# A change to a kernel

A Trainium2 kernel in raw Bass. Each change is traced through the code before it is run; then its result is given, and at the end why.

## The inputs

From the reference program:

~~~python
kernel_name = 'mk_gnn_preln_d4_gnn_r32_d9e126'
~~~

The reference program's inputs, by name, type and shape:

~~~text
x: float32 [3125, 16]
src: int32 [100000]
dst: int32 [100000]
edge_attr_16: float32 [100000, 16]
edge_type_8: int32 [100000]
edge_weight: float32 [100000]
L0_gnn_edge_emb: float32 [8, 256]
L0_gnn_w_ih: float32 [48, 16]
L0_gnn_w_hh: float32 [48, 16]
L0_gnn_b_ih: float32 [48]
L0_gnn_b_hh: float32 [48]
L1_gnn_W_msg: float32 [16, 256]
L1_gnn_b_msg: float32 [256]
L1_gnn_W_attn: float32 [16, 256]
L1_gnn_b_attn: float32 [256]
L2_gnn_w0: float32 [16, 128]
L2_gnn_b0: float32 [128]
L2_gnn_w1: float32 [128, 128]
L2_gnn_b1: float32 [128]
L2_gnn_w2: float32 [128, 128]
L2_gnn_b2: float32 [128]
L2_gnn_w3: float32 [128, 16]
L2_gnn_b3: float32 [16]
L3_gnn_W1: float32 [64, 32]
L3_gnn_b1: float32 [64]
L3_gnn_W2: float32 [16, 64]
L3_gnn_b2: float32 [16]
~~~

## The kernel

This version passes the check below. Parts that the changes do not touch are left out, as marked.

~~~python
from contextlib import ExitStack
import concourse.bass as bass
from concourse import mybir
ALU = mybir.AluOpType
ACT = mybir.ActivationFunctionType
AX = mybir.AxisListType
F32 = mybir.dt.float32
I32 = mybir.dt.int32
BF16 = mybir.dt.bfloat16
FP16 = mybir.dt.float16
P = 128
N, E, D = 3125, 100000, 16
# ... lines 13 to 20 stand in the diff
SLOTS = NT * P
IT = NT // (2 * TB)
ONE, FIELDS, REC = 16, 17, 24
WGT, SRC, TIX, LO, SRCC, KEY, LOE, NF = range(8)
K17 = D + 1
# ... lines 26 to 28 left out
KP = len(PARTS) * K17
BT = 8
NT2 = -(-(E // P + NB * NB) // (2 * BT)) * 2 * BT
# ... lines 32 to 38 left out
def makers(nc, ctx, stage):
    def sb(name, shape, dt=F32):
        return ctx.enter_context(nc.sbuf_tensor(f"{stage}_{name}", shape, dt))
    def ps(name, shape, dt=F32):
        return ctx.enter_context(nc.psum_tensor(f"{stage}_{name}", shape, dt))
    def sem(name):
        made = nc.alloc_semaphore(f"{stage}_{name}")
        ctx.callback(PAST.append, made)
        return made
# ... lines 48 to 53 left out
        pass
def record_keys(nc, a, m):
    with ExitStack() as ctx:
        sb, ps, sem = makers(nc, ctx, "rec")
        dst_i, src_i, typ_i, tmp_i = (sb(n, [EP, EC], I32) for n in ("dst_i", "src_i", "typ_i", "tmp_i"))
# ... lines 59 to 66 stand in the diff
        hole = sb("hole", [P, 32 * REC])
# ... lines 68 to 86 stand in the diff
            sp.wait_ge(hole_s, 6)
            whole = m.slots.rearrange("(p c n) k -> p c (n k)", p=P, n=32)
            sp.dma_start(whole, hole[:, None, :].to_broadcast([P, NT // 32, 32 * REC])).then_inc(holes_s, 16)
            sp.dma_start(m.slots2[0:SLOTS2, :].rearrange("(p c n) k -> p c (n k)", p=P, n=64),
                         hole2[:, :, :].rearrange("p n k -> p (n k)")[:, None, :].to_broadcast([P, NT2 // 64, 128])).then_inc(holes_s, 16)
# ... lines 92 to 94 left out
        def _(pool):
            pool.iota(m.iota_row[:, :], pattern=[[1, P]], base=0, channel_multiplier=0,
                      allow_small_or_imprecise_dtypes=True).then_inc(consts, 1)
            pool.iota(m.iota_col[:, :], pattern=[[0, 1]], base=0, channel_multiplier=1,
                      allow_small_or_imprecise_dtypes=True).then_inc(consts, 1)
            pool.iota(m.iota_tiles[:, :], pattern=[[1, NT]], base=0, channel_multiplier=0,
                      allow_small_or_imprecise_dtypes=True).then_inc(consts, 1)
# ... lines 102 to 107 stand in the diff
            nc.vector.tensor_scalar(m.above[:, :], m.iota_row[:, :], m.iota_col[:, 0:1], None, ALU.is_gt).then_inc(keys, 1)
            hv = hole[:, :].rearrange("p (n k) -> p n k", k=REC)
            nc.vector.memset(hole[:, :], 0.0).then_inc(hole_s, 1)
            dve.wait_ge(hole_s, 1)
            nc.vector.memset(hv[:, :, FIELDS + LO], -1.0).then_inc(hole_s, 1)
            nc.vector.memset(hv[:, :, FIELDS + KEY], -1.0).then_inc(hole_s, 1)
# ... lines 114 to 120 stand in the diff
            dve.wait_ge(mid, 2)
            nc.vector.tensor_copy(m.hi_f[:, :], tmp_i[:, :]).then_inc(keys, 1)
            nc.vector.tensor_copy(m.lo_f[:, :], tmp2_i[:, :]).then_inc(mid, 1)
            dve.wait_ge(mid, 3)
            dve.wait_ge(keys, 5)
            nc.vector.tensor_copy(edges[:, :, FIELDS + LO], m.lo_f[:, :]).then_inc(rec, 1)
            nc.vector.tensor_copy(edges[:, :, FIELDS + KEY], m.key_f[:, :]).then_inc(rec, 1)
            nc.vector.tensor_copy(edges[:, :, FIELDS + SRC], src_i[:, :]).then_inc(rec, 1)
            nc.vector.tensor_scalar(edges[:, :, FIELDS + SRCC], src_i[:, :], -float(CENTRE), None, ALU.add).then_inc(rec, 1)
            nc.vector.scalar_tensor_tensor(edges[:, :, FIELDS + TIX], src_i[:, :], 8.0, typ_i[:, :], ALU.mult, ALU.add).then_inc(rec, 1)
# ... lines 131 to 140 stand in the diff
            for k, what in enumerate((m.key_f, m.hi_f)):
                for half in range(2):
# ... lines 143 to 165 stand in the diff
        counted, step, mm = sem("counted"), sem("step"), sem("mm")
        block = ctx.enter_context(nc.Block())
        def column(t, s):
            return t[:, :].rearrange("p (j s) -> p j s", j=NS)[:, :, bass.ds(s, 1)]
# ... lines 170 to 177 stand in the diff
            with dve.Fori(0, SC // 2) as i:
                for h in range(2):
                    dve.wait_ge(used_d[h], i + 1)
                    one_hots(nc.vector, hot_lo, hot_hi, m.lo_f, m.hi_f, 2 * i + h, h).then_inc(hot_d[h], 1)
            dve.wait_ge(counted, 1)
            nc.vector.tensor_copy(cnt[:, :, :], by_dst[:, :].rearrange("p (j l) -> p j l", j=NS)).then_inc(step, 1)
            dve.wait_ge(step, 2)
            nc.vector.tensor_reduce(tot[:, :], cnt[:, :, :].rearrange("p j l -> p l j"), AX.X, ALU.add).then_inc(step, 1)
            dve.wait_ge(step, 3)
            nc.vector.tensor_tensor_scan(incl[:, :], one[:, :], tot[:, :], 0.0, ALU.mult, ALU.add).then_inc(step, 1)
            nc.vector.memset(m.blk_hot[:, :], 0.0).then_inc(step, 1)
            dve.wait_ge(step, 5)
            nc.vector.tensor_scalar(tiles_i[:, 0:1], incl[:, P - 1:P], float(2 * P - 1), None, ALU.add).then_inc(step, 1)
            dve.wait_ge(step, 6)
            nc.vector.tensor_single_scalar(tiles_i[:, 1:2], tiles_i[:, 0:1], 8, ALU.logical_shift_right).then_inc(step, 1)
# ... lines 193 to 216 stand in the diff
        @block.tensor
        def _(pe):
            clear(nc, m, by_dst[:, :])
            for h in range(2):
                pe.sem_inc(used_d[h], 1)
            with pe.Fori(0, SC // 2) as i:
                for h in range(2):
                    pe.wait_ge(hot_d[h], i + 1)
                    for j in range(NS):
                        last = nc.tensor.matmul(by_dst[:, j * P:(j + 1) * P], hot_hi[:, h, j, :], hot_lo[:, h, j, :],
                                                start=False, stop=True, skip_group_check=True)
                    last.then_inc(used_d[h], 1)
            for h in range(2):
# ... lines 230 to 250 stand in the diff
        row_i = sb("row_i", [EP, 2, NS], I32)
        staged = sb("staged", [EP, 2, NS, REC])
        row_in, row_used = pair("row_in"), pair("row_used")
        hots, looked, counted = pair("hots"), pair("looked"), pair("counted")
        state, at_row, rec_in, sent = pair("state"), pair("at_row"), pair("rec_in"), pair("sent")
        chain, seeded, loads = sem("chain"), sem("seeded"), sem("loads")
        edges = m.edges[:, :].rearrange("p (j s k) -> p j s k", j=NS, k=REC)
        key_rows = m.key_rows.rearrange("(j s) p -> s j p", j=NS)
        hi_rows = m.hi_rows.rearrange("(j s) p -> s j p", j=NS)
        turns = SC // 2
        block = ctx.enter_context(nc.Block())
        def column(t, s):
            return t[:, :].rearrange("p (j s) -> p j s", j=NS)[:, :, bass.ds(s, 1)]
        @block.sync
        def _(sp):
            with sp.Fori(0, turns) as i:
# ... lines 267 to 273 stand in the diff
                dve.sem_inc(row_used[h], 1)
            def one_hots(i, h):
                s = 2 * i + h
# ... lines 277 to 286 stand in the diff
                for j in range(NS):
                    last = nc.vector.scalar_tensor_tensor(same[:, j, :], key_row[:, h, j, :], m.key_f[:, bass.ds(s + j * SC, 1)],
                                                          m.below[0:EP, 0:EP], ALU.is_equal, ALU.mult,
                                                          accum_out=local[:, j:j + 1])
                last.then_inc(row_used[h], 1)
                dve.wait_ge(looked[h], i + 1)
                nc.vector.tensor_tensor(picked[:, :, :], found[h][:, :, :], hot_lo[:, h], ALU.mult).then_inc(chain, 1)
                dve.wait_ge(chain, 4 * s + 1)
                nc.vector.tensor_reduce(base[:, :], picked[:, :, :], AX.X, ALU.add).then_inc(chain, 1)
                dve.wait_ge(chain, 4 * s + 2)
                dve.wait_ge(row_used[h], i + 2)
                nc.vector.tensor_tensor(pos[:, 0, :], base[:, :], local[:, :], ALU.add).then_inc(chain, 1)
                dve.wait_ge(chain, 4 * s + 3)
# ... lines 300 to 306 stand in the diff
            with dve.Fori(0, turns - 1) as i:
                for h in range(2):
                    one_hots(i + h, 1 - h)
                    place(i, h)
            one_hots(turns - 1, 1)
            for h in range(2):
                place(turns - 1, h)
        @block.scalar
        def _(act):
            act.wait_ge(seeded, 1)
            with act.Fori(0, turns) as i:
                for h in range(2):
# ... lines 319 to 330 stand in the diff
                for h in range(2):
                    pe.wait_ge(hots[h], i + 1)
                    pe.wait_ge(state[h], i + 1)
                    for j in range(NS):
                        last = nc.tensor.matmul(found[h][:, j, :], hot_hi_t[:, h, j, :], next_sb[:, h, j * P:(j + 1) * P],
                                                start=True, stop=True, skip_group_check=True)
                    last.then_inc(looked[h], 1)
                    for j in range(NS):
                        last = nc.tensor.matmul(next_ps[:, j * P:(j + 1) * P], hot_hi[:, h, j, :], hot_lo[:, h, j, :],
                                                start=False, stop=True, skip_group_check=True)
                    last.then_inc(counted[h], 1)
        @block.gpsimd
# ... lines 343 to 359 stand in the diff
        zeroed, loaded, marks, step, all_in, spread = sem("zeroed"), sem("loaded"), sem("marks"), sem("step"), sem("all_in"), sem("spread")
        w_all, w_part = sb("w_all", [K17, 512]), sb("w_part", [K17, 3, 512], BF16)
        chan, row_i, row_f = sb("chan", [3 * D, 256]), sb("row_i", [3 * D, 1], I32), sb("row_f", [3 * D, 1])
        block = ctx.enter_context(nc.Block())
        @block.vector
        def _(dve):
# ... lines 366 to 369 left out
            nc.vector.tensor_single_scalar(row_i[:, :], row_i[:, :], D - 1, ALU.bitwise_and).then_inc(step, 1)
            dve.wait_ge(step, 1)
            nc.vector.tensor_copy(row_f[:, :], row_i[:, :]).then_inc(step, 1)
            dve.wait_ge(step, 2)
            nc.vector.tensor_scalar(m.widen[:, :], chan[:, :], row_f[:, 0:1], None, ALU.is_equal).then_inc(step, 1)
# ... lines 375 to 383 left out
        def _(pool):
            pool.iota(chan[:, :], pattern=[[1, D], [0, D]], base=0, channel_multiplier=0,
                      allow_small_or_imprecise_dtypes=True).then_inc(marks, 1)
            pool.iota(row_i[:, :], pattern=[[0, 1]], base=0, channel_multiplier=1).then_inc(marks, 1)
        @block.sync
        def _(sp):
            sp.wait_ge(zeroed, 4)
            n = 0
            def load(dst, src):
                nonlocal n
                n += 1
                sp.dma_start(dst, src).then_inc(loaded, 16)
            with nc.allow_non_contiguous_dma(reason="small weights, turned while they load"):
# ... lines 397 to 400 left out
                for dst, w, b, halves in ((m.gru_i, "L0_gnn_w_ih", "L0_gnn_b_ih", ((0, 3 * D, 0),)),
# ... lines 402 to 420 left out
            sp.sem_inc(all_in, 1)
# ... lines 422 to 425 left out
def bucket_table(nc, m):
    with ExitStack() as ctx:
        sb, ps, sem = makers(nc, ctx, "bt")
        iota, past = sb("iota", [NB, NT2]), sb("past", [NB, 2, NT2], BF16)
# ... lines 430 to 433 left out
        iota_s, mark_s, past_s, used, step, saved, row_in, ended = map(sem, names)
# ... lines 435 to 440 left out
        def _(sp):
# ... lines 442 to 444 left out
            sp.dma_start(row[:, :], m.ends_dram[None, :]).then_inc(row_in, 16)
        @block.vector
        def _(dve):
# ... lines 448 to 453 left out
            for s in range(NB):
                if s >= 2:
                    dve.wait_ge(used, s - 1)
                nc.vector.tensor_scalar(past[:, s % 2, :], iota[:, :], m.ends[:, s:s + 1], None, ALU.is_ge).then_inc(past_s, 1)
            dve.wait_ge(row_in, 16)
# ... lines 459 to 465 left out
            nc.vector.tensor_scalar(slot_i[:, :], slot_ps[:, 0:NT2], float((NB - 1) * (WIDTH_SLOTS + 1)), None, ALU.min).then_inc(step, 1)
# ... lines 467 to 482 left out
def adjacency(nc, m):
    total = NT2 // BT
    with ExitStack() as ctx:
        sb, ps, sem = makers(nc, ctx, "adj")
        rec, fld = sb("rec", [P, NT2, 2]), sb("fld", [P, 5, NT2])
# ... lines 488 to 494 left out
        rec_in, step, now_s, hot_s, done, evac, copied, cleared = map(sem, names)
# ... lines 496 to 498 left out
        def _(sp):
            sp.dma_start(rec[:, :, :], m.slots2[0:SLOTS2, :].rearrange("(q t) k -> q t k", q=P)).then_inc(rec_in, 16)
# ... lines 501 to 511 left out
        def _(dve):
            nc.vector.memset(zeros[:, :], 0.0).then_inc(cleared, 1)
            nc.vector.tensor_copy(iota16[:, :], m.iota_row[:, :])
            dve.wait_ge(rec_in, 16)
# ... lines 516 to 529 left out
            def turn(q, h):
                n = 2 * q + h
                wait(dve, done, (n - 1) * BT)
                nc.vector.tensor_copy(now[:, h, :, :], fld[:, :, bass.ds(n * BT, BT)]).then_inc(now_s, 1)
# ... lines 534 to 543 left out
        def _(act):
            act.wait_ge(cleared, 1)
            def strip(s):
                _, until = nc.values_load_multi_w_load_instructions(m.marks[0:1, bass.ds(s, 1), :].rearrange("o s k -> o (s k)"),
                                                                    engines=[mybir.EngineType.Activation], min_val=0, max_val=NT2)
                for k in range(GROUPS):
# ... lines 550 to 552 left out
                    nc.scalar.copy(whole[:, k, :], sums[:, k * 512:(k + 1) * 512]).then_inc(copied, 1)
                    act.wait_ge(copied, GROUPS * s + k + 1)
                    nc.scalar.copy(sums[:, k * 512:(k + 1) * 512], zeros[:, :]).then_inc(evac, 1 if k < GROUPS - 1 else 2)
# ... lines 556 to 579 left out
def normalise(nc, m, stage):
    with ExitStack() as ctx:
        sb, ps, sem = makers(nc, ctx, stage)
        mean, var, sq, eps = sb("mean", [P, NB]), sb("var", [P, NB]), sb("sq", [P, NB, D]), sb("eps", [P, 1])
        step, var_s, root_s = sem("step"), sem("var_s"), sem("root_s")
# ... lines 585 to 587 left out
        def _(dve):
# ... lines 589 to 593 left out
            nc.vector.tensor_tensor(m.h[:, :, :], m.x[:, :, :], mean[:, :, None].to_broadcast(wide), ALU.subtract).then_inc(step, 1)
# ... lines 595 to 601 left out
            nc.vector.tensor_tensor(m.h[:, :, :], m.h[:, :, :], var[:, :, None].to_broadcast(wide), ALU.mult).then_inc(step, 1)
# ... lines 603 to 608 left out
def type_table(nc, m):
    with ExitStack() as ctx:
        sb, ps, sem = makers(nc, ctx, "typ")
        turned = ps("turned", [D, NP])
        turned_s, rows_s, one = sem("turned_s"), sem("rows_s"), sem("one")
# ... lines 614 to 620 left out
        def _(act):
            act.wait_ge(one, 1)
            act.wait_ge(turned_s, 1)
            nc.scalar.copy(m.ht[0:D, :], turned[:, :]).then_inc(rows_s, 1)
        @block.vector
        def _(dve):
            nc.vector.memset(m.ht[:, :], 1.0).then_inc(one, 1)
    with ExitStack() as ctx:
        sb, ps, sem = makers(nc, ctx, "tab")
# ... lines 630 to 639 left out
        def _(act):
            act.wait_ge(made, 1)
            nc.scalar.copy(prod[:, :], table[:, :]).then_inc(out_s, 1)
# ... lines 643 to 655 left out
def clear(nc, m, ap):
    rows, cols = ap.shape
    for c in range(0, cols, 512):
        w = min(512, cols - c)
        last = nc.tensor.matmul(ap[:, c:c + w], m.zero_row[0:1, 0:rows], m.zero_row[0:1, 0:w], start=True, stop=True,
                                skip_group_check=True)
    return last
def middle(nc, m):
    part, groups, DEEP = NT // 8, NT // TB, 24
    turns, wide = NT // 32, 32 * NB
    with ExitStack() as ctx:
        sb, ps, sem = makers(nc, ctx, "mid")
        idx, ring = sb("idx", [P, NT], I32), sb("ring", [P, DEEP, TB, 2 * D])
        rec, split3 = sb("rec", [P, 2, TB, REC]), sb("split3", [P, 2, TB, KP], BF16)
        rest, out = sb("rest", [P, TB, K17]), sb("out", [KP, 2, TB * P], BF16)
        hot_d, hot_s = sb("hot_d", [P, 2, TB, P]), sb("hot_s", [P, 2, TB, P], BF16)
        src_i, hi_i, lo_i = (sb(n, [P, NT], I32) for n in ("src_i", "hi_i", "lo_i"))
        real, hi, hot, lo = sb("real", [P, NT]), sb("hi", [P, NT]), sb("hot", [P, NT, NB], BF16), sb("lo", [P, NT], BF16)
        ones, later, ones_f = sb("ones", [P, P], BF16), sb("later", [P, P], BF16), sb("ones_f", [NB, NB])
        cnt, blk_t = sb("cnt", [part, 8, NB], BF16), sb("blk_t", [part, 8, NB], BF16)
        n_sb, tiles_i, tiles = sb("n_sb", [NB, NB]), sb("tiles_i", [NB, 2, NB], I32), sb("tiles", [NB, NB])
        row_n, run, first, off = (sb(n, [NB, NB]) for n in ("row_n", "run", "first", "off"))
# ... lines 678 to 681 left out
        work, turned = ps("work", [P, 1024]), [ps("turned0", [KP, TB * P], BF16), ps("turned1", [KP, TB * P], BF16)]
        tally, small, base_ps, sums = ps("tally", [part, 512]), ps("small", [NB, 512]), ps("base_ps", [part, 512]), ps("sums", [P, 512])
# ... lines 684 to 692 left out
        rec_in, stored = [sem("rec_in0"), sem("rec_in1")], [sem("stored0"), sem("stored1")]
# ... lines 694 to 697 left out
        with ExitStack() as phase:
            seg_sb, _, _ = makers(nc, phase, "mids")
            rows, lows = seg_sb("rows", [part, 8, P]), seg_sb("lows", [part, 8, P], FP16)
# ... lines 701 to 703 left out
        slots = m.slots.rearrange("(q t) k -> q t k", q=P)
        feats = m.feat_t.rearrange("k (c n) -> c k n", n=TB * P)
# ... lines 706 to 891 left out
        def _(pe):
# ... lines 893 to 922 left out
            for c in range(8):
                for d in range(c + 1):
                    mask = later if d == c else ones
                    nc.tensor.matmul(base_ps[:, c * NB:(c + 1) * NB], mask[0:part, 0:part], cnt[:, d, :], start=d == 0, stop=False,
                                     skip_group_check=True)
                if c == 0:
# ... lines 929 to 931 left out
                    nc.tensor.matmul(small[:, 3 * NB:4 * NB], ones_f[:, :], tiles[:, :], start=True, stop=True,
                                     skip_group_check=True).then_inc(sums_s, 1)
# ... lines 934 to 963 left out
def gru(nc, m):
    with ExitStack() as ctx:
        sb, ps, sem = makers(nc, ctx, "gru")
        turned = ps("turned", [D, NP])
        mt = m.mt
        turned_s, one = sem("turned_s"), sem("one")
# ... lines 970 to 982 left out
        sb, ps, sem = makers(nc, ctx, "gat")
# ... lines 984 to 986 left out
        made, act_s, step = sem("made"), sem("act_s"), sem("step")
# ... lines 988 to 1029 left out
HB = 4
# ... lines 1031 to 1060 left out
        sb, ps, sem = makers(nc, ctx, "ar")
        row, rest = sb("row", [P, NB, W40]), sb("rest", [P, NB, D])
        step, saved = sem("step"), sem("saved")
# ... lines 1064 to 1082 left out
def segment_max(nc, m):
    with ExitStack() as ctx:
        sb, ps, sem = makers(nc, ctx, "mx")
        idx, ring = sb("idx", [P, 2, HB], I32), sb("ring", [P, 2, HB, W40])
        src_t, src_w = sb("src_t", [3 * D, 2, 512], BF16), sb("src_w", [P, 2, 512])
        feat, far, hot = sb("feat", [KP, 2, 512], BF16), sb("far", [P, 2, 512]), sb("hot", [P, 2, HB, P])
# ... lines 1089 to 1099 left out
        def _(sp):
            far_rows = m.far_row.rearrange("(c n) -> c n", n=512)
            feats = m.feat_t.rearrange("k (c n) -> k c n", n=512)
# ... lines 1103 to 1216 left out
        sb, ps, sem = makers(nc, ctx, "spt")
        step = sem("step")
# ... lines 1219 to 1228 left out
def soft_sums(nc, m):
    turns, sets = NT // 2, 3
    with ExitStack() as ctx:
        sb, ps, sem = makers(nc, ctx, "sm")
        feat, low = sb("feat", [KP, 2, 512], BF16), sb("low", [P, 2, 512], FP16)
# ... lines 1234 to 1245 left out
        def _(sp):
            low_rows = m.low_row.rearrange("(c n) -> c n", n=512)
            feats = m.feat_t.rearrange("k (c n) -> k c n", n=512)
# ... lines 1249 to 1268 left out
        def _(dve):
# ... lines 1270 to 1279 left out
            def enter(r):
                k = r % sets
                src = m.held[:, 2 * r:2 * r + 2, :][:, :, :, None].to_broadcast([P, 2, D, D])
# ... lines 1283 to 1377 left out
        sb, ps, sem = makers(nc, ctx, "att")
        none, total = sb("none", [P, NB, 256]), sb("total", [P, NB, D])
        step = sem("step")
# ... lines 1381 to 1395 left out
def convolve(nc, m, stage, layer, width):
    with ExitStack() as ctx:
        sb, ps, sem = makers(nc, ctx, stage)
# ... lines 1399 to 1410 left out
        def _(pe):
            for b in range(NB):
                nc.tensor.matmul(sums[:, b * P:(b + 1) * P], m.g[:, b, 0:width], m.twice[:, :], start=b % 4 == 0, stop=False,
                                 skip_group_check=True)
# ... lines 1415 to 1426 left out
        sb, ps, sem = makers(nc, ctx, stage)
# ... lines 1428 to 1440 left out
def project(nc, m, stage, k, width, activate):
    with ExitStack() as ctx:
        sb, ps, sem = makers(nc, ctx, stage)
# ... lines 1444 to 1451 left out
        def _(pe):
            if activate:
                pe.wait_ge(ready, 1)
            for b in range(NB):
                last = nc.tensor.matmul(out[:, b, :], m.hidden[:, b * P:(b + 1) * P], m.conv_w[k][:, :], start=True, stop=True,
                                        skip_group_check=True)
# ... lines 1458 to 1469 left out
        sb, ps, sem = makers(nc, ctx, "clo")
# ... lines 1471 to 1489 left out
        sb, ps, sem = makers(nc, ctx, "nf")
# ... lines 1491 to 1507 left out
def sheaf_rows(nc, m):
    with ExitStack() as ctx:
        sb, ps, sem = makers(nc, ctx, "shr")
        wide, rest = sb("wide", [P, NB, HW]), sb("rest", [P, NB, HW])
        filled, step, saved = sem("filled"), sem("step"), sem("saved")
        block = ctx.enter_context(nc.Block())
        @block.vector
        def _(dve):
# ... lines 1516 to 1518 left out
            nc.vector.tensor_copy(wide[:, :, D], m.dis[:, :]).then_inc(filled, 1)
            dve.wait_ge(filled, 3)
            split(nc, dve, step, wide[:, :, :], rest[:, :, :], [m.wide3[:, :, k, :] for k in range(3)])
        @block.sync
        def _(sp):
            sp.wait_ge(filled, 3)
            sp.dma_start(m.node20.rearrange("(b q) d -> q b d", q=P), wide[:, :, :]).then_inc(saved, 16)
            sp.wait_ge(saved, 16)
def sheaf_messages(nc, m):
    total = NT // TB
    with ExitStack() as ctx:
        sb, ps, sem = makers(nc, ctx, "sh")
# ... lines 1531 to 1550 left out
        def _(sp):
            low_rows = m.low_row.rearrange("(c n) -> c n", n=TB * P)
            def load(q, h):
                n = 2 * q + h
                wait(sp, hot_t_s, n - 1)
                sp.dma_start(low[:, h], low_rows[bass.ds(n, 1)].to_broadcast([P, TB * P])).then_inc(loaded[h], 16)
            batches(sp, total, 3, 1, load)
        @block.vector
        def _(dve):
            def indices(n, h):
                nc.vector.tensor_copy(idx[:, h, :], slot_field(m, n * TB, TB, SRC)).then_inc(idx_s, 1)
            def far_hots(q, h):
# ... lines 1563 to 1565 left out
                nc.vector.tensor_scalar(hot_t[:, :], low[:, h], m.iota_col[:, 0:1], None, ALU.is_equal).then_inc(hot_t_s, 1)
            def spread_hots(n, h):
                wait(dve, used, n - 1)
                nc.vector.tensor_tensor(hot[:, h], slot_field(m, n * TB, TB, LO)[:, :, None].to_broadcast([P, TB, P]),
                                        m.iota_row[:, None, :].to_broadcast([P, TB, P]), ALU.is_equal).then_inc(hot_s, 1)
# ... lines 1571 to 1633 left out
        def _(act):
            def network(n):
                act.wait_ge(et_s, n + 1)
                nc.scalar.copy(ends_t[:, :], et_ps[:, :]).then_inc(ends_t_s, 1)
                for half in range(2):
                    act.wait_ge(hp_s, 2 * n + half + 1)
                    nc.scalar.activation(hid[:, half * 512:(half + 1) * 512], hid_ps[:, half * 512:(half + 1) * 512], ACT.Relu,
                                         bias=m.mlp_b1[:, 0:1]).then_inc(hid_s, 1)
            def turn(q, h):
# ... lines 1643 to 1648 left out
                nc.scalar.copy(m.parts[:, bass.ds(n * TB, TB), :], three[:, h, :, 0, :]).then_inc(kept_s, 1)
# ... lines 1650 to 1652 left out
        def _(pe):
# ... lines 1654 to 1666 left out
            def turned_ends(n, h):
                pe.wait_ge(ends_s, n + 1)
                pe.sem_inc(m.pe_passed, 1)
# ... lines 1670 to 1676 left out
            def vectors(n, half):
                pe.wait_ge(hid_s, 2 * n + half + 1)
                if half == 0:
                    wait(pe, norm_s, n)
                for j in range(half * TB // 2, (half + 1) * TB // 2):
                    last = nc.tensor.matmul(v_ps[:, j, :], hid[:, j * P:(j + 1) * P], m.mlp2[:, :], start=True, stop=True,
                                            skip_group_check=True)
                last.then_inc(v_s, 1)
            def spread(n, h):
                pe.wait_ge(hot_s, n + 1)
                pe.wait_ge(three_s, n + 1)
                for k in range(TB // 2):
                    b = block_of(m, pe, n * TB + 2 * k)
                    for j in (2 * k, 2 * k + 1):
                        for part in range(3):
                            last = nc.tensor.matmul(sums[:, bass.ds(b * D, D)], hot[:, h, j, :],
                                                    three[:, h, j, 1, part * D:(part + 1) * D], start=False, stop=True,
                                                    skip_group_check=True)
# ... lines 1695 to 1716 left out
def to_sources(nc, m):
    with ExitStack() as outer:
        _, ps, _ = makers(nc, outer, "src")
        sums = ps("sums", [3 * D, NP])
        with ExitStack() as ctx:
# ... lines 1722 to 1731 left out
            def _(dve):
                dve.wait_ge(iota_s, 1)
                def turn(q, h):
                    t = 2 * q + h
                    wait(dve, used, t - 1)
                    nc.vector.tensor_scalar(hot[:, h, :], wide[:, :], slot_field(m, t, 1, SRCC), None, ALU.is_equal).then_inc(hot_s, 1)
                batches(dve, NT, 3, 1, turn)
            @block.scalar
            def _(act):
                def turn(q, h):
                    n = 2 * q + h
                    wait(act, used, (n - 1) * TB)
                    nc.scalar.copy(ring[:, h], m.parts[:, bass.ds(n * TB, TB), :]).then_inc(ring_s, 1)
# ... lines 1745 to 1759 left out
        with ExitStack() as ctx:
# ... lines 1761 to 1766 left out
            def _(act):
                nc.scalar.copy(total[:, :], sums[:, :]).then_inc(copied, 1)
# ... lines 1769 to 1788 left out
        sb, ps, sem = makers(nc, ctx, "fin")
# ... lines 1790 to 1805 left out
def build(nc, a, out):
# ... lines 1807 to 1810 left out
    m.key_rows, m.hi_rows = dram("key_rows", [EC, EP]), dram("hi_rows", [EC, EP])
    m.slots, m.spare = dram("slots", [SLOTS, REC]), dram("spare", [2, D])
    m.slot_keys, m.far_row, m.end_row = dram("slot_keys", [SLOTS + 2]), dram("far_row", [SLOTS]), dram("end_row", [SLOTS])
    m.feat_t = nc.dram_tensor("feat_t", [KP, SLOTS], BF16).ap()
# ... lines 1815 to 1819 left out
    m.row2_dram = nc.dram_tensor("row2_dram", [P, NT], I32).ap()
    m.dinv_dram = dram("dinv_dram", [NP])
    with ExitStack() as ctx:
        def on(scope):
            return lambda name, shape, dt=F32: scope.enter_context(nc.sbuf_tensor(name, shape, dt))
        sb = on(ctx)
        m.pool_passed, m.pe_passed = ctx.enter_context(nc.semaphore("pool_passed")), ctx.enter_context(nc.semaphore("pe_passed"))
        m.fields = sb("fields", [P, NT, NF])
        m.ident_bf, m.widen, m.w6 = sb("ident_bf", [P, P], BF16), sb("widen", [3 * D, 256], BF16), sb("w6", [KP, 512], BF16)
        m.ident, m.below, m.above = (sb(n, [P, P]) for n in ("ident", "below", "above"))
        m.iota_row, m.iota_col = sb("iota_row", [P, P]), sb("iota_col", [P, 1])
        m.zero_row = sb("zero_row", [1, 512])
        m.blk, m.pair = sb("blk", [1, NT], I32), sb("pair", [1, NT // 2], I32)
# ... lines 1833 to 1838 left out
        m.conv_w = [sb(f"conv_w{k}", list(s)) for k, s in enumerate(shapes)]
        m.conv_b = [sb(f"conv_b{k}", [s[1], 1]) for k, s in enumerate(shapes)]
        m.mlp1, m.mlp_b1, m.mlp2, m.mlp_b2 = sb("mlp1", [2 * D, P]), sb("mlp_b1", [P, 1]), sb("mlp2", [P, 2 * D]), sb("mlp_b2", [P, 2 * D])
        early = ExitStack()
        m.blk_hot = on(early)("blk_hot", [NB, NT])
        with ExitStack() as scope:
# ... lines 1845 to 1851 stand in the diff
        weights(nc, a, m)
        with ExitStack() as scope:
            rb = on(scope)
            m.ht, m.sums = rb("ht", [D + 1, NP]), rb("sums", [P, NB, 20])
# ... lines 1856 to 1858 left out
            m.mt = rb("mt", [D + 1, NP])
# ... lines 1860 to 1862 left out
        with ExitStack() as scope:
            rb = on(scope)
            m.top3, m.held = rb("top3", [P, NB, 3, 256], BF16), rb("held", [P, NT, D])
# ... lines 1866 to 1871 left out
            m.acc = rb("acc", [P, NB, 512])
# ... lines 1873 to 1875 left out
        with ExitStack() as scope:
            rb = on(scope)
            m.table, m.marks = rb("table", [1, NT2, 2], I32), rb("marks", [1, NB, 8], I32)
            bucket_table(nc, m)
            adjacency(nc, m)
        with ExitStack() as scope:
            rb = on(scope)
            m.strips, m.twice = rb("strips", [P, RING, NP]), rb("twice", [P, P])
            m.strip_in = [scope.enter_context(nc.semaphore(f"strip_in{k}")) for k in range(RING)]
            m.strip_used = scope.enter_context(nc.semaphore("strip_used"))
            m.g, m.agg, m.hidden, m.dinv_row = rb("g", [P, NB, P]), rb("agg", [P, NP]), rb("hidden", [P, NP]), rb("dinv_row", [P, NP])
            normalise(nc, m, "n2")
            node_factors(nc, m)
            convolve(nc, m, "c0", 0, D)
            dense(nc, m, "d0", 0)
            project(nc, m, "p1", 1, P, False)
# ... lines 1892 to 1897 left out
        with ExitStack() as scope:
            rb = on(scope)
# ... lines 1900 to 1920 left out
~~~

## The check

Each version is built for the chip and then run in the instruction-level simulator with its race detector on. The run must end, and the outputs must be finite and agree with the reference within bounds. A version can fail by a data race, a semaphore race, a deadlock, NaN or inf, wrong values, a read of memory that it has not written, or a refusal by the build. The simulator fills memory that was never written with NaN and refuses most reads of bytes that still belong to an earlier tile.

## Change 1, to the kernel above

~~~diff
--- before.py
+++ after.py
@@ -13,8 +13,10 @@
 NB = -(-N // P)
 NP = NB * P
 TAIL = N - (NB - 1) * P
-EP, EC = 125, 800
-NS = 4
+EP, EC = P, 784
+MAIN, REST = E // P, E % P
+NX = NB + 1
+NS = 8
 SC = EC // NS
 TB = 8
 NT = -(-2 * ((E + NB * (2 * P - 1)) // (2 * P)) // (2 * TB)) * 2 * TB
@@ -59,8 +61,8 @@
         tmp2_i = sb("tmp2_i", [EP, EC], I32)
         wgt = sb("wgt", [EP, EC])
         feat = sb("feat", [EP, EC * D // 4])
-        rows = sb("rows", [100, 2, 8, EP])
-        turned = ps("turned", [100, 2, 4, P])
+        rows = sb("rows", [SC, 2, 8, EP])
+        turned = ps("turned", [SC, 2, 4, P])
         idx_in, feat_in, feat_free = sem("idx_in"), sem("feat_in"), sem("feat_free")
         keys, mid, rec = sem("keys"), sem("mid"), sem("rec")
         turned_s, rows_s, rows_out, consts = sem("turned_s"), sem("rows_s"), sem("rows_out"), sem("consts")
@@ -68,19 +70,22 @@
         hole2 = sb("hole2", [P, 64, 2])
         holes_s, hole_s = sem("holes_s"), sem("hole_s")
         edges = m.edges[:, :].rearrange("p (c k) -> p c k", k=REC)
-        feats = a["edge_attr_16"].rearrange("(p c) d -> p (c d)", p=EP)
+        feats = a["edge_attr_16"][0:MAIN * P, :].rearrange("(p c) d -> p (c d)", p=P)
+        filled = sem("filled")
         block = ctx.enter_context(nc.Block())
         @block.sync
         def _(sp):
-            sp.dma_start(dst_i[:, :], a["dst"].rearrange("(p c) -> p c", p=EP)).then_inc(idx_in, 16)
-            sp.dma_start(src_i[:, :], a["src"].rearrange("(p c) -> p c", p=EP)).then_inc(idx_in, 16)
-            sp.dma_start(typ_i[:, :], a["edge_type_8"].rearrange("(p c) -> p c", p=EP)).then_inc(idx_in, 16)
-            sp.dma_start(wgt[:, :], a["edge_weight"].rearrange("(p c) -> p c", p=EP)).then_inc(idx_in, 16)
+            for k, (to, name) in enumerate(((dst_i, "dst"), (src_i, "src"), (typ_i, "edge_type_8"), (wgt, "edge_weight"))):
+                sp.dma_start(to[:, 0:MAIN], a[name][0:MAIN * P].rearrange("(p c) -> p c", p=P)).then_inc(idx_in, 16)
+                sp.wait_ge(filled, k + 1)
+                sp.dma_start(to[0:REST, MAIN:MAIN + 1], a[name][MAIN * P:E, None]).then_inc(idx_in, 16)
             q = EC * D // 4
             for c in range(4):
                 if c:
                     sp.wait_ge(feat_free, c)
-                sp.dma_start(feat[:, :], feats[:, c * q:(c + 1) * q]).then_inc(feat_in, 16)
+                n = min(q, MAIN * D - c * q)
+                sp.dma_start(feat[:, 0:n], feats[:, c * q:c * q + n]).then_inc(feat_in, 16)
+            sp.dma_start(feat[0:REST, n:n + D], a["edge_attr_16"][MAIN * P:E, :]).then_inc(feat_in, 16)
             sp.wait_ge(rows_s, 4)
             for k, dram in ((0, m.key_rows), (1, m.hi_rows)):
                 sp.dma_start(dram.rearrange("(g t) p -> t g p", g=8), rows[:, k, :, :]).then_inc(rows_out, 16)
@@ -102,6 +107,8 @@
             pool.memset(m.zero_row[:, :], 0.0).then_inc(consts, 1)
         @block.vector
         def _(dve):
+            for to, value in ((dst_i, NB * P), (src_i, 0), (typ_i, 0), (wgt, 0.0)):
+                nc.vector.memset(to[:, MAIN:EC], value).then_inc(filled, 1)
             dve.wait_ge(consts, 3)
             nc.vector.tensor_scalar(m.ident[:, :], m.iota_row[:, :], m.iota_col[:, 0:1], None, ALU.is_equal).then_inc(keys, 1)
             nc.vector.tensor_scalar(m.below[:, :], m.iota_row[:, :], m.iota_col[:, 0:1], None, ALU.is_lt).then_inc(keys, 1)
@@ -114,7 +121,7 @@
             nc.vector.memset(hv[:, :, FIELDS + SRCC], -3.0 * CENTRE).then_inc(hole_s, 1)
             nc.vector.memset(hole2[:, :, :].bitcast(BF16)[:, :, 0:2], -1.0).then_inc(hole_s, 1)
             nc.vector.memset(hole2[:, :, 1], 0.0).then_inc(hole_s, 1)
-            dve.wait_ge(idx_in, 64)
+            dve.wait_ge(idx_in, 128)
             nc.vector.tensor_single_scalar(tmp_i[:, :], dst_i[:, :], 7, ALU.logical_shift_right).then_inc(mid, 1)
             nc.vector.tensor_single_scalar(tmp2_i[:, :], dst_i[:, :], P - 1, ALU.bitwise_and).then_inc(mid, 1)
             nc.vector.tensor_copy(m.key_f[:, :], dst_i[:, :]).then_inc(keys, 1)
@@ -131,10 +138,14 @@
             nc.vector.tensor_copy(edges[:, :, FIELDS + WGT], wgt[:, :]).then_inc(rec, 1)
             nc.vector.memset(edges[:, :, ONE], 1.0).then_inc(rec, 1)
             nc.vector.memset(edges[:, :, FIELDS + LOE], 0.0).then_inc(rec, 1)
+            dve.wait_ge(rec, 8)
+            dve.wait_ge(feat_free, 5)
+            for p0, p1, c0 in ((0, REST, MAIN + 1), (REST, 64, MAIN), (64, P, MAIN)):
+                nc.vector.tensor_copy(edges[p0:p1, c0:EC, :], hv[p0:p1, 0:EC - c0, :]).then_inc(rec, 1)
             for k in range(2):
                 for half in range(2):
                     dve.wait_ge(turned_s, 2 * k + half + 1)
-                    nc.vector.tensor_copy(rows[:, k, 4 * half:4 * half + 4, :], turned[:, half, :, 0:EP]).then_inc(rows_s, 1)
+                    nc.vector.tensor_copy(rows[:, k, 4 * half:4 * half + 4, :], turned[:, half, :, :]).then_inc(rows_s, 1)
         @block.tensor
         def _(pe):
             pe.wait_ge(keys, 5)
@@ -143,23 +154,26 @@
                     if k:
                         pe.wait_ge(rows_s, half + 1)
                     for g in range(4):
-                        c = 100 * (4 * half + g)
-                        last = nc.tensor.transpose(turned[:, half, g, 0:EP], what[:, c:c + 100], m.ident[0:EP, 0:EP])
+                        c = SC * (4 * half + g)
+                        last = nc.tensor.transpose(turned[:, half, g, :], what[:, c:c + SC], m.ident[:, :])
                     last.then_inc(turned_s, 1)
         @block.scalar
         def _(act):
             for c in range(4):
+                n = min(EC // 4, MAIN - c * EC // 4)
                 act.wait_ge(feat_in, 16 * (c + 1))
-                nc.scalar.copy(edges[:, c * SC:(c + 1) * SC, 0:D],
-                               feat[:, :].rearrange("p (c d) -> p c d", d=D)).then_inc(feat_free, 1)
+                nc.scalar.copy(edges[:, c * EC // 4:c * EC // 4 + n, 0:D],
+                               feat[:, 0:n * D].rearrange("p (c d) -> p c d", d=D)).then_inc(feat_free, 1)
+            act.wait_ge(feat_in, 80)
+            nc.scalar.copy(edges[0:REST, MAIN, 0:D], feat[0:REST, n * D:(n + 1) * D]).then_inc(feat_free, 1)
 def histogram(nc, m):
     with ExitStack() as ctx:
         sb, ps, sem = makers(nc, ctx, "hist")
-        hot_lo, hot_hi = sb("hot_lo", [EP, 2, NS, P], BF16), sb("hot_hi", [EP, 2, NS, NB], BF16)
-        by_dst, small = ps("by_dst", [NB, NS * P]), ps("small", [P, 512])
+        hot_lo, hot_hi = sb("hot_lo", [EP, 2, NS, P], BF16), sb("hot_hi", [EP, 2, NS, NX], BF16)
+        by_dst, small = ps("by_dst", [NX, NS * P]), ps("small", [P, 512])
         blk_ps = ps("blk_ps", [1, 2, 512])
-        cnt, tot, incl, one = sb("cnt", [NB, NS, P]), sb("tot", [NB, P]), sb("incl", [NB, P]), sb("one", [NB, P])
-        tiles_i, tiles, start = sb("tiles_i", [NB, 2], I32), sb("tiles", [NB, 1]), sb("start", [NB, 2])
+        cnt, tot, incl, one = sb("cnt", [NX, NS, P]), sb("tot", [NX, P]), sb("incl", [NX, P]), sb("one", [NX, P])
+        tiles_i, tiles, start = sb("tiles_i", [NX, 2], I32), sb("tiles", [NX, 1]), sb("start", [NX, 2])
         past, blk_f = sb("past", [NB, NT]), sb("blk_f", [1, NT])
         hot_d = [sem("hot_d0"), sem("hot_d1")]
         used_d = [sem("used_d0"), sem("used_d1")]
@@ -170,8 +184,8 @@
         def one_hots(eng, lo, hi, lo_f, hi_f, s, h):
             eng.tensor_tensor(lo[:, h], column(lo_f, s).to_broadcast([EP, NS, P]),
                               m.iota_row[0:EP, None, :].to_broadcast([EP, NS, P]), ALU.is_equal)
-            return eng.tensor_tensor(hi[:, h], column(hi_f, s).to_broadcast([EP, NS, NB]),
-                                     m.iota_row[0:EP, None, 0:NB].to_broadcast([EP, NS, NB]), ALU.is_equal)
+            return eng.tensor_tensor(hi[:, h], column(hi_f, s).to_broadcast([EP, NS, NX]),
+                                     m.iota_row[0:EP, None, 0:NX].to_broadcast([EP, NS, NX]), ALU.is_equal)
         @block.vector
         def _(dve):
             nc.vector.memset(one[:, :], 1.0).then_inc(step, 1)
@@ -193,24 +207,24 @@
             dve.wait_ge(step, 7)
             nc.vector.tensor_scalar(tiles[:, :], tiles_i[:, 1:2], 2.0, None, ALU.mult).then_inc(step, 1)
             dve.wait_ge(mm, 1)
-            nc.vector.tensor_copy(start[:, 0:1], small[0:NB, 0:1]).then_inc(step, 1)
+            nc.vector.tensor_copy(start[:, 0:1], small[0:NX, 0:1]).then_inc(step, 1)
             nc.vector.tensor_tensor(incl[:, :], incl[:, :], tot[:, :], ALU.subtract).then_inc(step, 1)
             dve.wait_ge(step, 10)
             nc.vector.tensor_tensor(start[:, 1:2], start[:, 0:1], tiles[:, :], ALU.add).then_inc(step, 1)
-            nc.vector.scalar_tensor_tensor(m.first[:, 0, :], start[:, 0:1].to_broadcast([NB, P]), float(P), incl[:, :],
+            nc.vector.scalar_tensor_tensor(m.first[:, 0, :], start[:, 0:1].to_broadcast([NX, P]), float(P), incl[:, :],
                                            ALU.mult, ALU.add).then_inc(step, 1)
             for j in range(1, NS):
                 dve.wait_ge(step, 11 + j)
                 nc.vector.tensor_tensor(m.first[:, j, :], m.first[:, j - 1, :], cnt[:, j - 1, :], ALU.add).then_inc(step, 1)
-            nc.vector.tensor_scalar(past[:, :], m.iota_tiles[0:NB, :], start[:, 1:2], None, ALU.is_ge).then_inc(step, 1)
-            dve.wait_ge(step, 16)
-            nc.vector.scalar_tensor_tensor(m.blk_hot[:, :], m.iota_tiles[0:NB, :], start[:, 0:1], past[:, :], ALU.is_ge,
+            nc.vector.tensor_scalar(past[:, :], m.iota_tiles[0:NB, :], start[0:NB, 1:2], None, ALU.is_ge).then_inc(step, 1)
+            dve.wait_ge(step, NS + 12)
+            nc.vector.scalar_tensor_tensor(m.blk_hot[:, :], m.iota_tiles[0:NB, :], start[0:NB, 0:1], past[:, :], ALU.is_ge,
                                            ALU.subtract)
             dve.wait_ge(mm, 2)
             h = NT // 2
             nc.vector.tensor_scalar(blk_f[:, :].rearrange("o (a t) -> o a t", a=2), blk_ps[:, :, 0:h], float(NB - 1), None,
                                     ALU.min).then_inc(step, 1)
-            dve.wait_ge(step, 17)
+            dve.wait_ge(step, NS + 13)
             nc.vector.tensor_copy(m.pair[:, :], blk_f[:, :].rearrange("o (t a) -> o t a", a=2)[:, :, 0])
             nc.vector.tensor_copy(m.blk[:, :], blk_f[:, :]).then_inc(step, 1)
             nc.vector.tensor_copy(m.indeg[:, :], small[:, 64:64 + NB]).then_inc(step, 1)
@@ -230,21 +244,21 @@
                 pe.wait_ge(used_d[h], SC // 2 + 1)
             pe.sem_inc(counted, 1)
             pe.wait_ge(step, 8)
-            nc.tensor.matmul(small[0:NB, 0:1], m.above[0:NB, 0:NB], tiles[:, :], start=True, stop=True)
-            nc.tensor.matmul(small[:, 64:64 + NB], tot[:, :], m.ident[0:NB, 0:NB], start=True, stop=True).then_inc(mm, 1)
-            pe.wait_ge(step, 16)
+            nc.tensor.matmul(small[0:NX, 0:1], m.above[0:NX, 0:NX], tiles[:, :], start=True, stop=True)
+            nc.tensor.matmul(small[:, 64:64 + NB], tot[0:NB, :], m.ident[0:NB, 0:NB], start=True, stop=True).then_inc(mm, 1)
+            pe.wait_ge(step, NS + 12)
             h = NT // 2
             for k in range(2):
-                last = nc.tensor.matmul(blk_ps[:, k, 0:h], one[:, 0:1], past[:, k * h:(k + 1) * h], start=True, stop=True)
+                last = nc.tensor.matmul(blk_ps[:, k, 0:h], one[0:NB, 0:1], past[:, k * h:(k + 1) * h], start=True, stop=True)
             last.then_inc(mm, 1)
 def rank_and_scatter(nc, m):
     with ExitStack() as ctx:
         sb, ps, sem = makers(nc, ctx, "rank")
         pair = lambda n: [sem(n + "0"), sem(n + "1")]
-        key_row, hi_row = sb("key_row", [EP, 2, NS, EP]), sb("hi_row", [NB, 2, NS, EP])
-        hot_lo, hot_hi = sb("hot_lo", [EP, 2, NS, P], BF16), sb("hot_hi", [EP, 2, NS, NB], BF16)
-        hot_hi_t = sb("hot_hi_t", [NB, 2, NS, EP])
-        next_sb, next_ps = sb("next_sb", [NB, 2, NS * P]), ps("next_ps", [NB, NS * P])
+        key_row, hi_row = sb("key_row", [EP, 2, NS, EP]), sb("hi_row", [NX, 2, NS, EP])
+        hot_lo, hot_hi = sb("hot_lo", [EP, 2, NS, P], BF16), sb("hot_hi", [EP, 2, NS, NX], BF16)
+        hot_hi_t = sb("hot_hi_t", [NX, 2, NS, EP])
+        next_sb, next_ps = sb("next_sb", [NX, 2, NS * P]), ps("next_ps", [NX, NS * P])
         found = [ps("found0", [EP, NS, P]), ps("found1", [EP, NS, P])]
         picked, same = sb("picked", [EP, NS, P]), sb("same", [EP, NS, EP])
         base, local, pos = sb("base", [EP, NS]), sb("local", [EP, NS]), sb("pos", [EP, 4, NS], I32)
@@ -267,7 +281,7 @@
                 for h in range(2):
                     sp.wait_ge(row_used[h], i + 1)
                     sp.dma_start(key_row[:, h], key_rows[bass.ds(2 * i + h, 1)].to_broadcast([EP, NS, EP])).then_inc(row_in[h], 16)
-                    sp.dma_start(hi_row[:, h], hi_rows[bass.ds(2 * i + h, 1)].to_broadcast([NB, NS, EP])).then_inc(row_in[h], 16)
+                    sp.dma_start(hi_row[:, h], hi_rows[bass.ds(2 * i + h, 1)].to_broadcast([NX, NS, EP])).then_inc(row_in[h], 16)
         @block.vector
         def _(dve):
             for h in range(2):
@@ -277,10 +291,10 @@
                 dve.wait_ge(counted[h], i + 1)
                 nc.vector.tensor_tensor(hot_lo[:, h], column(m.lo_f, s).to_broadcast([EP, NS, P]),
                                         m.iota_row[0:EP, None, :].to_broadcast([EP, NS, P]), ALU.is_equal)
-                nc.vector.tensor_tensor(hot_hi[:, h], column(m.hi_f, s).to_broadcast([EP, NS, NB]),
-                                        m.iota_row[0:EP, None, 0:NB].to_broadcast([EP, NS, NB]), ALU.is_equal)
+                nc.vector.tensor_tensor(hot_hi[:, h], column(m.hi_f, s).to_broadcast([EP, NS, NX]),
+                                        m.iota_row[0:EP, None, 0:NX].to_broadcast([EP, NS, NX]), ALU.is_equal)
                 dve.wait_ge(row_in[h], (i + 1) * 32)
-                nc.vector.tensor_scalar(hot_hi_t[:, h], hi_row[:, h], m.iota_col[0:NB, 0:1], None,
+                nc.vector.tensor_scalar(hot_hi_t[:, h], hi_row[:, h], m.iota_col[0:NX, 0:1], None,
                                         ALU.is_equal).then_inc(hots[h], 1)
             def place(i, h):
                 s = 2 * i + h
@@ -300,7 +314,7 @@
                 nc.vector.tensor_single_scalar(pos[:, 1, :], pos[:, 0, :], 7, ALU.logical_shift_right)
                 nc.vector.tensor_single_scalar(pos[:, 2, :], pos[:, 0, :], P - 1, ALU.bitwise_and).then_inc(chain, 1)
                 dve.wait_ge(chain, 4 * s + 4)
-                dve.wait_ge(sent[h], i * 64 + 16)
+                dve.wait_ge(sent[h], i * 16 * NS + 16)
                 nc.vector.scalar_tensor_tensor(row_i[:, h], pos[:, 2, :], float(NT), pos[:, 1, :], ALU.mult,
                                                ALU.add).then_inc(at_row[h], 1)
             one_hots(0, 0)
@@ -319,12 +333,15 @@
                     s = 2 * i + h
                     act.wait_ge(counted[1 - h], i + 1 + h)
                     nc.scalar.copy(next_sb[:, h], next_ps[:, :]).then_inc(state[h], 1)
-                    act.wait_ge(sent[h], i * 64 + 16)
+                    act.wait_ge(sent[h], i * 16 * NS + 16)
                     nc.scalar.copy(staged[:, h], edges[:, :, bass.ds(s, 1), :].rearrange("p j o k -> p j (o k)")).then_inc(rec_in[h], 1)
         @block.tensor
         def _(pe):
-            nc.tensor.matmul(next_ps[:, :], m.ident[0:NB, 0:NB], m.first[:, :, :].rearrange("p j l -> p (j l)"),
-                             start=True, stop=True, skip_group_check=True).then_inc(seeded, 1)
+            first = m.first[:, :, :].rearrange("p j l -> p (j l)")
+            for c in range(0, NS * P, 512):
+                last = nc.tensor.matmul(next_ps[:, c:c + 512], m.ident[0:NX, 0:NX], first[:, c:c + 512], start=True, stop=True,
+                                        skip_group_check=True)
+            last.then_inc(seeded, 1)
             for h in range(2):
                 pe.sem_inc(counted[h], 1)
             with pe.Fori(0, turns) as i:
@@ -343,17 +360,21 @@
         def _(pool):
             for h in range(2):
                 pool.dma_start(m.spare[h:h + 1, :], m.zero_row[0:1, 0:D]).then_inc(sent[h], 16)
-            with pool.Fori(0, turns) as i:
+            def send(i, h, streams):
+                pool.wait_ge(rec_in[h], i + 1)
+                pool.sem_inc(m.pool_passed, 1)
+                pool.wait_ge(at_row[h], i + 1)
+                pool.sem_inc(m.pool_passed, 1)
+                for j in range(streams):
+                    pool.indirect_dma_start(m.slots, bass.IndirectOffsetOnAxis(ap=row_i[:, h, j:j + 1], axis=0),
+                                            staged[:, h, j, :], None).then_inc(sent[h], 16)
+            with pool.Fori(0, turns - 1) as i:
                 for h in range(2):
-                    pool.wait_ge(rec_in[h], i + 1)
-                    pool.sem_inc(m.pool_passed, 1)
-                    pool.wait_ge(at_row[h], i + 1)
-                    pool.sem_inc(m.pool_passed, 1)
-                    for j in range(NS):
-                        pool.indirect_dma_start(m.slots, bass.IndirectOffsetOnAxis(ap=row_i[:, h, j:j + 1], axis=0),
-                                                staged[:, h, j, :], None).then_inc(sent[h], 16)
+                    send(i, h, NS)
             for h in range(2):
-                pool.wait_ge(sent[h], turns * 64 + 16)
+                send(turns - 1, h, NS - 1)
+            for h in range(2):
+                pool.wait_ge(sent[h], turns * 16 * NS)
 def weights(nc, a, m):
     with ExitStack() as ctx:
         sb, ps, sem = makers(nc, ctx, "wts")
@@ -1845,7 +1866,7 @@
             rb = on(scope)
             m.iota_tiles, m.edges = rb("iota_tiles", [P, NT]), rb("edges", [EP, EC * REC])
             m.key_f, m.hi_f, m.lo_f = (rb(n, [EP, EC]) for n in ("key_f", "hi_f", "lo_f"))
-            m.first = rb("first", [NB, NS, P])
+            m.first = rb("first", [NX, NS, P])
             record_keys(nc, a, m)
             histogram(nc, m)
             rank_and_scatter(nc, m)
~~~

### Trace

1. Hunks in diff order.
 - Constants: EP 125→128, EC 800→784, new MAIN, REST, NX, and NS 4→8.
 - record_keys: `rows` and `turned` take SC partitions; the index loads split in two (sems `filled`, `idx_in`); the feature loads gain a fifth DMA (sem `feat_in`).
 - DVE: pad memsets, `idx_in` wait 128, hole copies over the padding of `edges`.
 - PE: transposes of 98 columns. ACT: uneven last chunk plus a tail copy (`feat_free` up to 5).
 - histogram: NX rows, step counts written with NS.
 - rank: NX rows, seeding in 512-column pieces, `sent` counts, last turn peeled with NS-1 streams.
 - build: `m.first` gets NX rows.

2. Numbers. NB=25, MAIN=781, 781·128=99968, REST=32, NX=26, SC=98, turns=49. 128·784=100352, so there are 352 pads. NT: 106375//256=415, doubled 830, rounded up to 832.

3. Index loads. The DVE memsets `to[:, MAIN:EC]` need no wait and increment `filled` 1 to 4. SP issues the main DMA (columns 0:781, disjoint from the memset), waits for `filled` k+1, then writes `to[0:REST, 781:782]`. Eight DMAs give 128, and `dve.wait_ge(idx_in, 128)` takes the whole sum, so no partial mix meets it. The memset-to-read path on DVE goes through `filled`, SP and `idx_in`. Shapes [32,1] agree. Nothing wrong here.

4. Feature loads. q=3136 and feats has 12496 columns. For c=0,1,2, n=3136; for c=3, n=min(3136, 3088)=3088. Bytes: the remainder goes to `feat[0:32, 3088:3104]`, beside the main part and within 3136. SP has waited `feat_free` 3 before both, so the old chunk is consumed. The addressing is right.

5. Can each `feat_in` wait be met only by its own DMA? For c=0 only DMA 0 is in flight, total 16. For c=1, DMA 1 is issued after `feat_free` 1, which ACT raises after its wait on 16; total 32. c=2 is the same, 48.
 At c=3 SP issues `sp.dma_start(feat[:, 0:n], ...).then_inc(feat_in, 16)`, and the next line, with no wait between, issues `sp.dma_start(feat[0:REST, n:n + D], ...).then_inc(feat_in, 16)`. Both are outstanding from a value of 48.
 ACT then runs `act.wait_ge(feat_in, 16 * (c + 1))`, which is 64, and copies `feat[:, 0:3088]`. The value 64 is met by 16 from the large DMA, by 16 from the 2 KiB remainder, or by a mixture.

6. Does the queue order close that? The Trainium skill's DMA page says that completion is not FIFO per issuing engine, and that two in-flight DMAs sharing one semaphore let a wait pass before the earlier one has landed. Both are on SP, but issue order gives no completion order. The later `act.wait_ge(feat_in, 80)` covers the total, yet it stands after the c=3 copy. So the wait for 64 can be met by different increments, and the copy behind it may read bytes still being written. This stands on the printed lines.

7. The rest of the ACT and DVE work. c=3: columns 588 to 780, n=193, 193·16=3088; the tail goes to column 781 of partitions 0:32. `rec` counts LO, KEY, SRC, SRCC, TIX, WGT, ONE, LOE = 8, so `wait_ge(rec, 8)` is met. `feat_free` reaches 5 from ACT, which needs only SP loads issued before SP's `rows_s` wait; no cycle. The hole copies start at partitions 0, 32 and 64, with 32, 32 and 64 rows, columns 782 or 781 to 783, and the hole memsets precede on the same engine with `rec` 8 later.

8. Transposes: `turned` is [98, 2, 4, 128], each half 512 fp32, one bank; the output is [98,128] against a full identity. `rows` [98,2,8,128] matches the `g=8`, t=98 store.

9. histogram. `by_dst` takes 2 banks, `small` 1, `blk_ps` 2: five of eight. `clear` covers each 512 columns. Steps: memset 1, cnt 2, tot 3, scan 4, memset 5, then 6, 7, 8, start 9, incl 10, start1 11, first0 12, j=1..7 up to 19, past 20 = NS+12, blk_f 21 = NS+13. PE also waits for 20. `tot[0:NB, :]` and `m.ident[0:NB, 0:NB]` share K=25. It counts out.

10. rank. PSUM: `next_ps` 2 banks, `found0` and `found1` 2 each, six. Seeding starts each bank once, then start=False adds. `sent[h]` before turn i holds 16+128i, matching `i * 16 * NS + 16`. The end: 16+48·128+7·16=6272=49·128, exactly `turns * 16 * NS`. Each such wait takes the whole sum outstanding.

11. Pads: dst 3200 gives hi 25, lo 0. Columns 782 and 783 are j=7, s=96,97, the last turn, and are skipped by NS-1. Column 781 is s=95, turn 47, h=1: 96 pads rank 0 to 95 in block 25. Its start is at most tile 830, so slots end at most at 830·128+95, below 106496. They write hole records, so values agree.

12. Space: the visible rank buffers come to about 48 KB beside 75 KB of edges and about 17 KB of keys, iota and first; `fields` adds 23.3 KB. This is well under the usable 208 KiB, though some persistent tiles are left out.

13. Weighing. Shapes, counts, PSUM and pad placement hold. The one fault is the wait for 64 on `feat_in` with two unordered DMAs behind it, present on every schedule since nothing separates their issue. A data race on `feat` is its consequence; the ambiguous wait is met first. The forecast is a semaphore race in record_keys.

Verdict before the run: it fails with a semaphore race (chance of passing: 10 in 100).

### Result

The version failed with a semaphore race.

~~~text
SemaphoreRace: Activation (I-163) waits for semaphore $103 rec_feat_in >= 64, which can be met by SP (I-70) (incremented it to 64) and also by SP (I-71) (incremented it to 80): on hardware the wait may pass after either.
~~~

## Trying a fix

Step 5 found it: I-163 is the c=3 wait for 64, I-70 the large chunk's load, I-71 the remainder's load. The repair makes the c=3 copy wait for 80, both increments; the tail copy's separate wait is then redundant.

~~~diff
--- before.py
+++ after.py
@@ -162,8 +162,7 @@
             for c in range(4):
                 n = min(EC // 4, MAIN - c * EC // 4)
-                act.wait_ge(feat_in, 16 * (c + 1))
+                act.wait_ge(feat_in, 16 * (c + 1) if c < 3 else 80)
                 nc.scalar.copy(edges[:, c * EC // 4:c * EC // 4 + n, 0:D],
                                feat[:, 0:n * D].rearrange("p (c d) -> p c d", d=D)).then_inc(feat_free, 1)
-            act.wait_ge(feat_in, 80)
             nc.scalar.copy(edges[0:REST, MAIN, 0:D], feat[0:REST, n * D:(n + 1) * D]).then_inc(feat_free, 1)
 def histogram(nc, m):
~~~

With 48 already counted, 80 needs both outstanding loads, so neither increment can stand in for the other. The waits for 16, 32 and 48 each have one load in flight, since the next waits for `feat_free`. Both loads are issued without waiting for the c=3 copy, so no cycle arises. No space or count changes. What remains is a second fault in the rank stage or the padding, hidden so far; the printed counts speak against it. Chance of passing: 80 in 100.

The patched version passed the check.

The patched version passed the check; it was not run on a chip. The patch cures the fault: the c=3 copy now follows both loads outstanding, and the remainder keeps its own DMA. It adds one order that the data do not need, since that copy does not read the remainder yet waits for it, which gives up their overlap. Removing the later wait was not tested alone.

## Why change 1 failed

The deciding rule comes from the Trainium skill's DMA page: two DMAs in flight on one semaphore can let a wait pass before the earlier one has landed. With DMA increments such as these two, one that the wait did not count is safe only if ordered after the wait or after the counted increments; the remainder's was neither.

Before the change there was no fifth DMA, and `sp.wait_ge(feat_free, c)` kept one feature load outstanding.

A chip could be harmed: ACT may copy `feat[:, 0:n * D]` while part of the large load has not landed. No run shows that.

The trace in hindsight. The forecast was right. Steps 5 and 6 decided it: step 5 followed `feat_in` to a wait with two DMAs outstanding, and step 6 refused issue order as a defence. Step 7's `feat_free` count of 5 rests on four chunk copies and the tail copy, and recounts correctly. Step 10's sum, 16+48·128+7·16=6272=49·128, also holds. The patched version keeps the padding, the NX rows, the NS=8 step counts and the peeled last turn, and the simulator found no fault in them. Step 12's space total rested partly on left-out lines; the pass shows that the build fits.

To carry over. When a change adds a DMA to a semaphore, check each wait that does not count its increment. The increment is safe if it is ordered after the wait, or after the increments that the wait counts; if it is ordered after neither, it can stand in for one of them.
